# A change to a kernel

A Trainium2 kernel in raw Bass. Each change is traced through the code before it is run; then its result is given, and at the end why.

## The inputs

The reference program's inputs, by name, type and shape:

~~~text
x: float32 [64, 64, 128]
ctx_1024: float32 [64, 64, 128]
mask_BxS2_ik1: int32 [64, 64]
L0_attn_W_qkv: float32 [384, 128]
L0_attn_W_proj: float32 [128, 128]
L0_xattn_Wq: float32 [128, 128]
L0_xattn_bq: float32 [128]
L0_xattn_Wk: float32 [128, 128]
L0_xattn_bk: float32 [128]
L0_xattn_Wv: float32 [128, 128]
L0_xattn_bv: float32 [128]
L0_xattn_Wo: float32 [128, 128]
L0_xattn_bo: float32 [128]
L0_xattn_temperature: float32 [16, 1, 1]
L0_ffn_router_w: float32 [8, 128]
L0_ffn_router_b: float32 [8]
L0_ffn_gate_w: float32 [8, 512, 128]
L0_ffn_up_w: float32 [8, 512, 128]
L0_ffn_down_w: float32 [8, 128, 512]
L1_attn_Wq: float32 [128, 1024]
L1_attn_Wk: float32 [128, 1024]
L1_attn_Wv: float32 [128, 1024]
L1_attn_Wo: float32 [1024, 128]
L1_attn_bo: float32 [128]
L1_ffn_clip_x: float32 [1]
L1_ffn_clip_down: float32 [1]
L1_ffn_w_gate: float32 [352, 128]
L1_ffn_w_up: float32 [352, 128]
L1_ffn_w_down: float32 [128, 352]
~~~

## The kernel

This version passes the check below. Parts that the changes do not touch are left out, as marked.

~~~python
from contextlib import ExitStack
import numpy as np
import concourse.bass as bass
from concourse import mybir
P = 128
B, T, C = 64, 64, 128
NU = B * T // P
H = 16
D0 = C // H
EPS = 1e-5
NEG = -1e30
F32 = mybir.dt.float32
# ... lines 13 to 17 left out
AX = mybir.AxisListType
# ... lines 19 to 34 left out
    for blk in range(n_blocks - 3, n_blocks):
# ... lines 36 to 43 left out
    for blk in range(n_blocks - 3, n_blocks):
# ... lines 45 to 65 left out
    for blk in range(n_blocks):
# ... lines 67 to 70 left out
    for blk in range(2):
# ... lines 72 to 75 left out
    for blk in range(n_blocks - 2, n_blocks):
        step(blk, blk % 2, prev=True, nxt=n_blocks - 1 - blk)
    epilogue()
def narrow_attention_phase(nc, k):
    UB = 4
    NB = NU // UB
    ALL = 2 * NB
    BB = 2 * UB
    TOK = UB * P
# ... lines 85 to 90 left out
    with ExitStack() as ctx:
        def sb(name, shape, dt=F32):
            return ctx.enter_context(nc.sbuf_tensor(f"n_{name}", shape, dt))
        def ps(name, shape):
            return ctx.enter_context(nc.psum_tensor(f"n_{name}_ps", shape, F32))
        def sem(name):
            return nc.alloc_semaphore(f"n_{name}")
# ... lines 98 to 134 left out
        G_ps = ps("G", [P, 512])
# ... lines 136 to 233 left out
        def _(sp):
# ... lines 235 to 271 left out
            for q in kept:
                sp.wait_ge(q, NB // 2 * 16)
# ... lines 274 to 325 left out
        def _(pe):
# ... lines 327 to 331 left out
            def project_k(nb, p, rel):
# ... lines 333 to 337 left out
                nc.tensor.matmul(G_ps[:], wk[cross][:], src, start=True, stop=True).then_inc(k_ps, 1)
            def project_q(nb):
                pe.wait_ge(kT_ready, nb + 1)
                nc.tensor.matmul(G_ps[:], wq[is_cross(nb)][:], xnT[:], start=True, stop=True).then_inc(q_ps, 1)
# ... lines 342 to 492 left out
        def _(act):
            def evacuate_xT(nb):
# ... lines 495 to 497 left out
                nc.scalar.activation(xnT[:], G_ps[:], ACT.Copy).then_inc(xnT_ready, 1)
            def evacuate_k(nb):
# ... lines 500 to 502 left out
                if is_cross(nb):
                    nc.scalar.activation(KT[:], G_ps[:], ACT.Identity, bias=bk[:, 0:1]).then_inc(kT_ready, 1)
                else:
                    nc.scalar.activation(KT[:], G_ps[:], ACT.Copy).then_inc(kT_ready, 1)
            def evacuate_q(nb, p):
# ... lines 508 to 515 left out
                else:
                    nc.scalar.activation(QT[:, p, :], G_ps[:], ACT.Copy).then_inc(qT_ready, 1)
            def evacuate_v(nb, p):
# ... lines 519 to 521 left out
                for r in range(2):
                    half = slice(64 * r, 64 * r + 64)
# ... lines 524 to 526 left out
            def evacuate_oT(blk):
# ... lines 528 to 530 left out
                nc.scalar.activation(OT[:], G_ps[:], ACT.Copy).then_inc(oT_ready, 1)
            def normalise2(nb):
# ... lines 533 to 537 left out
                for u in range(UB):
                    last = nc.scalar.activation(xn2[:, i % 2, u, :], k.X[:, i * UB + u, :], ACT.Identity,
                                                bias=centre2[:, u:u + 1], scale=rstd2[:, u:u + 1])
                last.then_inc(xn2_ready, 1)
            def evacuate_x2T(nb, bank):
# ... lines 543 to 546 left out
                nc.scalar.activation(x2T[:], bank, ACT.Copy).then_inc(x2T_ready, 1)
            def keep_logits(nb, bank):
                i = nb - NB
                act.wait_ge(l_ps, i + 1)
                nc.scalar.activation(k.LG[:, i * UB:(i + 1) * UB, :], bank[:, 0:UB * NE].rearrange("p (u e) -> p u e", e=NE),
                                     ACT.Copy).then_inc(l_ready, 1)
            def exponentials(blk, u):
                act.wait_ge(d_ready, blk * UB + u + 1)
                nc.scalar.activation(E[:, u % 2, :], E[:, u % 2, :], ACT.Exp,
                                     scale=1.0 if is_cross(blk) else float(D0) ** -0.5).then_inc(e_ready, 1)
            def evacuate_e(blk, u):
# ... lines 558 to 561 left out
                nc.scalar.activation(ET[:, u % 2, :], ET_ps[:], ACT.Copy).then_inc(et_ready, 1)
            def prologue():
# ... lines 564 to 570 left out
                for dst, staged, _ in narrowed[0:2]:
                    nc.scalar.activation(dst[:], staged[:], ACT.Copy).then_inc(causal_ready, 1)
# ... lines 573 to 582 left out
            def step(blk, p, prev, nxt):
                cross = is_cross(blk)
                routed = cross and blk >= NB + 2
                for u in range(UB):
                    if isinstance(blk, int) and blk == NB - 2 and u == 1:
                        act.wait_ge(bias_ps, 1)
                        nc.scalar.activation(bias_row[:], PV_ps[:, 0:C], ACT.Copy).then_inc(bias_ready, 1)
# ... lines 590 to 622 left out
        def _(dve):
            def statistics(nb):
# ... lines 625 to 636 left out
                nc.vector.tensor_scalar(var_eps[:], mv[:, :, 1], EPS, None, ALU.add).then_inc(var_ready, 1)
# ... lines 638 to 645 left out
            def subtract_max(blk, u):
# ... lines 647 to 649 left out
                nc.vector.tensor_reduce(row_max[:, u % 2, :], src, AX.X, ALU.max).then_inc(max_done, 1)
# ... lines 651 to 656 left out
            def normalise_o(blk, u, p):
# ... lines 658 to 664 left out
                nc.vector.tensor_tensor(O[:, p, u, :].rearrange("p (j r e) -> p j r e", j=PAIRS, r=2),
                                        pv[:, :, 0:2 * D0].rearrange("p j (r e) -> p j r e", r=2),
                                        rsum[:].rearrange("p (j r) -> p j r", r=2).unsqueeze(3)
                                        .broadcast_to([P, PAIRS, 2, D0]), ALU.mult).then_inc(o_ready, 1)
# ... lines 669 to 675 left out
            def statistics2(nb):
# ... lines 677 to 686 left out
                nc.vector.tensor_scalar(var2_eps[:], mv2[:, :, 1], EPS, None, ALU.add).then_inc(var2_ready, 1)
            def centres2(nb):
# ... lines 689 to 692 left out
                nc.vector.scalar_tensor_tensor(out=centre2[:], in0=mv2[:, :, 0], scalar=-1.0, in1=rstd2[:],
                                               op0=ALU.mult, op1=ALU.mult).then_inc(centre2_ready, 1)
            def add_residual(blk):
# ... lines 696 to 699 left out
                nc.vector.tensor_tensor(x, G_ps[:].rearrange("p (u c) -> p u c", u=UB), x, ALU.add).then_inc(x_done, 1)
            def query_tables():
# ... lines 702 to 704 left out
                nc.vector.tensor_scalar(qscale[:], temp[:], float(D0) ** -0.5, None, ALU.mult).then_inc(q_tables, 1)
                dve.wait_ge(q_tables, 2)
                nc.vector.tensor_scalar(qbias[:], bq[:], qscale[:, 0:1], None, ALU.mult).then_inc(q_tables, 1)
# ... lines 708 to 748 left out
    def sb(name, shape, dt=F32):
        return ctx.enter_context(nc.sbuf_tensor(f"a1_{name}", shape, dt))
# ... lines 751 to 772 left out
    def sb(name, shape, dt=F32):
        return ctx.enter_context(nc.sbuf_tensor(f"m0_{name}", shape, dt))
# ... lines 775 to 797 left out
def plan_phase(nc, k):
# ... lines 799 to 805 left out
    with ExitStack() as ctx:
        def sb(name, shape, dt=F32):
            return ctx.enter_context(nc.sbuf_tensor(f"p_{name}", shape, dt))
        def ps(name):
            return ctx.enter_context(nc.psum_tensor(f"p_{name}_ps", [P, 512], F32))
        def sem(name):
            return nc.alloc_semaphore(f"p_{name}")
# ... lines 813 to 887 left out
        def _(dve):
# ... lines 889 to 909 left out
            tt(chosen[:, 0:N].rearrange("p (u e) -> p u e", e=NE), hot[:, 0], hot[:, 1], ALU.add).then_inc(chosen_ready, 1)
# ... lines 911 to 924 left out
            ts(base_rows[:], base[:], float(P), None, ALU.mult).then_inc(chain, 1)
# ... lines 926 to 929 left out
            nc.vector.tensor_reduce(expert_col[:], past[:], AX.X, ALU.add).then_inc(column_ready, 1)
# ... lines 931 to 940 left out
            def hot_ones(i, u, q, wait_for):
                if wait_for is not None:
                    dve.wait_ge(placed, wait_for)
                ts(row_hot[:, q], row_no[:], row_f[:, i, bass.ds(u, 1)], None, ALU.is_equal)
                ts(tile_hot[:, q], tile_no[:], tile_f[:, i, bass.ds(u, 1)], token_no[:, 0, bass.ds(u, 1)],
                   ALU.is_equal, ALU.mult).then_inc(hot_ready, 1)
# ... lines 947 to 956 left out
def expert_phase(nc, k):
# ... lines 958 to 963 left out
    with ExitStack() as ctx:
        def sb(name, shape, dt=F32):
            return ctx.enter_context(nc.sbuf_tensor(f"e_{name}", shape, dt))
        def ps(name):
            return ctx.enter_context(nc.psum_tensor(f"e_{name}_ps", [P, 512], F32))
        def sem(name):
            return nc.alloc_semaphore(f"e_{name}")
# ... lines 971 to 979 left out
        G_ps = [ps(f"G{i}") for i in range(2)]
        U_ps = [ps(f"U{i}") for i in range(2)]
# ... lines 982 to 988 left out
        silu_ready = sem("silu_ready")
# ... lines 990 to 992 left out
        y_ready = sem("y_ready")
        stored = [sem("stored0"), sem("stored1")]
# ... lines 995 to 1007 left out
        def _(sp):
            def body(t, j, left):
                p = j % 2
                wait_here(sp, y_ready, t + 1, passed)
                sp.dma_start(k.slot_out[bass.ds(t * P, P), :], y[:, p, :]).then_inc(stored[p], 16)
                if isinstance(t, int) and t == Q - 1:
                    for dst, name in k.wide_constants:
                        sp.dma_start(dst[:], k.d[name]).then_inc(k.wide_in, 16)
            tiles(sp, body)
            for p, q in enumerate(stored):
                sp.wait_ge(q, (NT + 1 - p) // 2 * 16)
        @block.scalar
        def _(act):
            def fetch(t, p):
# ... lines 1022 to 1025 left out
                nc.scalar.activation(up_here[:, p, :], up_w[:, bass.ds(e * F, F)], ACT.Copy).then_inc(w_here, 1)
# ... lines 1027 to 1029 left out
            def body(t, j, left):
# ... lines 1031 to 1034 left out
                nc.scalar.activation(silu[:, p, :], G_ps[p][:], ACT.Silu).then_inc(silu_ready, 1)
# ... lines 1036 to 1038 left out
            for nb in range(2):
                nc.scalar.activation(k.where[:, nb], k.slots[:, :, nb * 2:nb * 2 + 2], ACT.Copy).then_inc(k.where_ready, 1)
        @block.tensor
        def _(pe):
# ... lines 1043 to 1060 left out
            def down(t, j, e):
                p = j % 2
                pe.wait_ge(hT_ready, t + 1)
                if later(t, 2):
                    pe.wait_ge(y_ready, t - 1)
                for c in range(FC):
                    mm = nc.tensor.matmul(Y_ps[p][:, 0:C], hT[:, p, c * P:(c + 1) * P], down_w[:, bass.ds(e * F + c * C, C)],
                                          start=(c == 0), stop=(c == FC - 1))
                mm.then_inc(y_done, 1)
# ... lines 1070 to 1084 left out
        def _(dve):
# ... lines 1086 to 1090 left out
            def output(t, p):
                dve.wait_ge(y_done, t + 1)
                if later(t, 2):
                    dve.wait_ge(stored[p], (t // 2) * 16)
                nc.vector.tensor_copy(y[:, p, :], Y_ps[p][:, 0:C]).then_inc(y_ready, 1)
# ... lines 1096 to 1099 left out
            def body(t, j, left):
# ... lines 1101 to 1105 left out
                dve.wait_ge(silu_ready, t + 1)
# ... lines 1107 to 1109 left out
                nc.vector.tensor_tensor(hT[:, p, :], U_ps[p][:], silu[:, p, :], ALU.mult).then_inc(hT_ready, 1)
# ... lines 1111 to 1122 left out
def wide_attention_phase(nc, k):
    UB = 2
    NB = NU // UB
    BB = 2 * UB
    TOK = UB * P
    D1 = 64
    G = H // 4
# ... lines 1130 to 1134 left out
    with ExitStack() as ctx:
        def sb(name, shape, dt=F32):
            return ctx.enter_context(nc.sbuf_tensor(f"{n}_{name}", shape, dt))
        def ps(name, shape):
            return ctx.enter_context(nc.psum_tensor(f"{n}_{name}_ps", shape, F32))
        def sem(name):
            return nc.alloc_semaphore(f"{n}_{name}")
# ... lines 1142 to 1168 left out
        S_ps = ps("S", [P, GH, 512])
        setup = sem("setup")
# ... lines 1171 to 1210 left out
        def _(pool):
# ... lines 1212 to 1249 left out
            def prologue():
                nc.gpsimd.memset(minus_half[:], -0.5).then_inc(setup, 1)
# ... lines 1252 to 1254 left out
                pool.wait_ge(setup, 1)
# ... lines 1256 to 1282 left out
        def _(pe):
# ... lines 1284 to 1320 left out
            def scores(blk, g):
# ... lines 1322 to 1328 left out
                for h in range(GH):
                    half = slice(64 * (h % 2), 64 * (h % 2) + 64)
# ... lines 1331 to 1411 left out
        def _(act):
            def normalise(nb):
# ... lines 1414 to 1416 left out
                for u in range(UB):
                    last = nc.scalar.activation(xn[:, u, :], k.X[:, nb * UB + u, :], ACT.Identity,
                                                bias=centre[:, u:u + 1], scale=rstd[:, u:u + 1])
                last.then_inc(xn_ready, 1)
            def keep_xT(nb):
# ... lines 1422 to 1424 left out
                nc.scalar.activation(xnT_v[:], xnT[:], ACT.Copy).then_inc(xnT_v_ready, 1)
# ... lines 1426 to 1433 left out
            def evacuate_v(blk, g):
# ... lines 1435 to 1438 left out
                nc.scalar.activation(V[:, g % 2].rearrange("p b e -> p (b e)"), V_ps, ACT.Copy).then_inc(v_ready, 1)
            def exponentials(blk, g):
                act.wait_ge(d_ready, blk * G + g + 1)
                nc.scalar.activation(E[:, g % 2, :], E[:, g % 2, :], ACT.Exp, scale=SCALE).then_inc(e_ready, 1)
            def evacuate_e(blk, g):
# ... lines 1444 to 1447 left out
                nc.scalar.activation(ET[:, g % 2, :], KE_ps[:], ACT.Copy).then_inc(et_ready, 1)
            def evacuate_o(blk, g):
# ... lines 1450 to 1453 left out
                nc.scalar.activation(OT[:, g % 2].rearrange("p u j t -> p u (j t)"), VQ_ps[:, :, 0:2 * P], ACT.Copy)\
                    .then_inc(ot_ready, 1)
            def slots_of(nb, p):
# ... lines 1457 to 1459 left out
                nc.scalar.activation(where[:, p], k.slots[:, :, bass.ds(nb * UB, UB)], ACT.Copy).then_inc(where_ready, 1)
# ... lines 1461 to 1487 left out
        def _(dve):
            def combine(nb, i, p):
# ... lines 1490 to 1492 left out
                for u in range(UB):
                    x = k.X[:, nb * UB + u, :]
                    last = nc.vector.scalar_tensor_tensor(out=x, in0=expert_rows[:, p, i, u, :],
                                                          scalar=k.gates[:, i, bass.ds(nb * UB + u, 1)], in1=x,
                                                          op0=ALU.mult, op1=ALU.add)
                last.then_inc(combined, 1)
            def statistics(nb):
                wait_here(dve, combined, nb * 2 + 2, passed)
                for u in range(UB):
                    last = nc.vector.bn_stats(stats[:, u, :], k.X[:, nb * UB + u, :])
# ... lines 1503 to 1508 left out
                nc.vector.tensor_scalar(var_eps[:], mv[:, :, 1], EPS, None, ALU.add).then_inc(var_ready, 1)
            def centres(nb):
# ... lines 1511 to 1513 left out
                nc.vector.scalar_tensor_tensor(out=centre[:], in0=mv[:, :, 0], scalar=-1.0, in1=rstd[:],
                                               op0=ALU.mult, op1=ALU.mult).then_inc(centre_ready, 1)
            def products(bank, dst):
                src = bank.rearrange("p (r t) -> p r t", t=T)
                for i, table in enumerate((cos, sin)):
                    last = nc.vector.tensor_tensor(dst[:, i].rearrange("p a (b t) -> p (a b) t", t=T), src,
                                                   table[:].unsqueeze(1).broadcast_to([P, 2 * BB, T]), ALU.mult)
# ... lines 1521 to 1533 left out
            def subtract_max(blk, g):
# ... lines 1535 to 1538 left out
                nc.vector.tensor_reduce(top, src, AX.X, ALU.max).then_inc(max_ready, 1)
# ... lines 1540 to 1542 left out
                nc.vector.tensor_tensor(E[:, g % 2, :].rearrange("p (h u t) -> p h u t", u=UB, t=T), src,
                                        top.unsqueeze(3).broadcast_to([P, GH, UB, T]), ALU.subtract).then_inc(d_ready, 1)
            def reciprocals(blk, g):
                n_ = blk * G + g
                dve.wait_ge(e_ready, n_ + 1)
                nc.vector.tensor_reduce(row_sum[:, g % 2, :], E[:, g % 2, :].rearrange("p (j t) -> p j t", t=T), AX.X, ALU.add)\
# ... lines 1549 to 1553 left out
            def add_residual(blk):
                dve.wait_ge(x_biased, blk + 1)
                dve.wait_ge(y_ps, (blk + 1) * G)
                x = k.X[:, bass.ds(blk * UB, UB), :]
                nc.vector.tensor_tensor(x, Y_ps[:, 0:TOK].rearrange("p (u c) -> p u c", u=UB), x, ALU.add)\
# ... lines 1559 to 1597 left out
MAGIC = 1.5 * 2.0 ** 23
QMAX = 127.0
def tail_phase(nc, k):
    UB = 4
    NB = NU // UB
    BB = 2 * UB
    TOK = UB * P
    I = k.d["L1_ffn_w_down"].shape[1]
    NC = (I + P - 1) // P
    ROWS = [min(P, I - c * P) for c in range(NC)]
    LAST = ROWS[-1]
# ... lines 1609 to 1611 left out
    with ExitStack() as ctx:
        def sb(name, shape, dt=F32):
            return ctx.enter_context(nc.sbuf_tensor(f"{n}_{name}", shape, dt))
        def ps(name, shape, dt=F32):
            return ctx.enter_context(nc.psum_tensor(f"{n}_{name}_ps", shape, dt))
        def sem(name):
            return nc.alloc_semaphore(f"{n}_{name}")
        ctxT = sb("ctxT", [P, AHEAD, TOK])
# ... lines 1620 to 1629 left out
        xnT = sb("xnT", [P, 2, TOK])
# ... lines 1631 to 1635 left out
        ET = sb("ET", [T, TOK])
# ... lines 1637 to 1641 left out
        wT = sb("wT", [P, 2, NC * P], BF16)
# ... lines 1643 to 1650 left out
        h_max = sb("h_max", [P, NB * NC])
        all_max = sb("all_max", [P, 4])
        scale = sb("scale", [P, 2])
        inv = sb("inv", [P, 2])
        gu_scale = sb("gu_scale", [P, 2 * NC])
        out_scale = sb("out_scale", [P, 1])
        out_row = sb("out_row", [P, C])
        tx = sb("tx", [P, 2, TOK])
        xq = sb("xq", [P, 2, TOK], BF16)
# ... lines 1660 to 1666 stand in the diff
        xT_ps = ps("xT", [P, 512])
        S_ps = [ps(f"S{i}", [P, 512]) for i in range(2)]
        ET_ps = ps("ET", [P, 512])
        PV_ps = [ps(f"PV{i}", [P, 512]) for i in range(2)]
        T_ps = [ps(f"T{i}", [P, 1024], BF16) for i in range(2)]
        G_ps = S_ps
        U_ps = [ET_ps, PV_ps[0]]
        D_ps = [xT_ps, PV_ps[1]]
# ... lines 1675 to 1677 left out
        setup = sem("setup")
# ... lines 1679 to 1718 left out
        g_ps = sem("g_ps")
        u_ps = sem("u_ps")
        silu_ready = sem("silu_ready")
        h_done = sem("h_done")
# ... lines 1723 to 1728 stand in the diff
        d_ps = sem("d_ps")
        y_scaled = sem("y_scaled")
        y_ready = sem("y_ready")
        stored = [sem("stored0"), sem("stored1")]
        N_WEIGHTS = 2 * NC + 2
        out_d = k.out.rearrange("(u r) t d -> (r t) u d", r=2)
        block = ctx.enter_context(nc.Block())
        def units(blk):
            return slice(blk * UB, (blk + 1) * UB)
        @block.sync
        def _(sp):
            def load_ctx(nb):
                p = nb % AHEAD
                if nb >= AHEAD:
                    sp.wait_ge(pv_ps, nb - AHEAD + 1)
                sp.dma_start(ctxT[:, p, :], d["ctxT"][:, nb * TOK:(nb + 1) * TOK]).then_inc(ctx_in[p], 16)
                sp.dma_start(ctxK[:, p, :, :], d["ctxK"][:, nb * BB:(nb + 1) * BB, :]).then_inc(ctx_in[p], 16)
            sp.dma_start(mask[:], d["mask"]).then_inc(mask_in, 16)
            load_ctx(0)
            for w, name in zip(w_rows, ("L1_ffn_w_gate", "L1_ffn_w_up")):
                for c in range(NC):
                    sp.dma_start(w[0:ROWS[c], c, :], d[name][c * P:c * P + ROWS[c], :]).then_inc(w_in, 16)
            sp.dma_start(w_down[:], d["L1_ffn_w_down"]).then_inc(w_in, 16)
# ... lines 1752 to 1763 stand in the diff
                pool.wait_ge(var_ready[s], nb + 1)
                if nb >= 1:
                    pool.wait_ge(xn_ready if s == 0 else XN_ready, nb)
                nc.gpsimd.tensor_tensor(rstd[s][:], var_eps[s][:], minus_half[:], ALU.pow).then_inc(rstd_ready[s], 1)
            def normalise_e(nb):
                pool.wait_ge(rsum_ready, nb + 1)
                e = E[:, nb % 2]
                nc.gpsimd.tensor_tensor(e, e, rsum[:, nb % 2, :].unsqueeze(2).broadcast_to([P, UB, T]), ALU.mult)\
                    .then_inc(en_ready, 1)
            def normalise(nb):
                pool.wait_ge(centre_ready[1], nb + 1)
                for u in range(UB):
                    last = nc.gpsimd.tensor_scalar(XN[:, nb * UB + u, :], k.X[:, nb * UB + u, :], rstd[1][:, u:u + 1],
                                                   centre[1][:, u:u + 1], ALU.mult, ALU.add)
                last.then_inc(XN_ready, 1)
            def quantise_x(blk):
                if blk >= 2:
                    pool.wait_ge(xq_ready, blk - 1)
                t = tx[:, blk % 2, :]
                nc.gpsimd.tensor_scalar(t, XN[:, units(blk), :].rearrange("p u c -> p (u c)"), inv[:, 0:1], MAGIC,
                                        ALU.mult, ALU.add).then_inc(tx_ready, 1)
                if blk >= 2:
# ... lines 1786 to 1797 stand in the diff
            power(0, 0)
            pool.wait_ge(rstd_ready[0], 1)
            for g, w in enumerate(w_rows):
                nc.gpsimd.memset(w[LAST:P, NC - 1, :], 1.0).then_inc(setup, 1)
# ... lines 1802 to 1809 stand in the diff
            for blk in range(NB):
                if blk >= 2:
                    normalise(blk - 2)
                if blk + 3 < NB:
# ... lines 1814 to 1816 left out
                if blk >= 1:
                    power(1, blk - 1)
            power(1, NB - 1)
            pool.wait_ge(scale_steps, 2)
# ... lines 1821 to 1827 stand in the diff
            def transpose_x(nb):
                pe.wait_ge(xn_ready, nb + 1)
                if nb >= 1:
                    pe.wait_ge(xnT_ready, nb)
# ... lines 1832 to 1834 left out
            def scores(nb):
# ... lines 1836 to 1845 left out
                for b in range(BB):
                    half = slice(64 * (b % 2), 64 * (b % 2) + 64)
                    mm = nc.tensor.matmul(bank[half, (b // 2) * T:(b // 2 + 1) * T], xnT[:, p, b * T:(b + 1) * T],
# ... lines 1849 to 1857 left out
            def weigh_values(blk):
# ... lines 1859 to 1861 left out
                for b in range(BB):
                    half = slice(64 * (b % 2), 64 * (b % 2) + 64)
                    mm = nc.tensor.matmul(PV_ps[blk % 2][half, (b // 2) * C:(b // 2 + 1) * C], ET[:, b * T:(b + 1) * T],
# ... lines 1865 to 1873 left out
            def transpose_weights():
# ... lines 1875 to 1878 left out
                for c in range(NC):
                    mm = nc.tensor.transpose(T_ps[1][0:ROWS[c], c * P:(c + 1) * P], wd_q[:, c * P:c * P + ROWS[c]], k.identb[:])
# ... lines 1881 to 1888 left out
            def gate_up(blk, chunks):
                pe.wait_ge(xqT_ready, blk + 1)
                for c in chunks:
                    n_ = blk * NC + c
# ... lines 1893 to 1909 stand in the diff
            transpose_x(0)
            pe.wait_ge(pad_ready, 1)
            scores(0)
            transpose_x(1)
# ... lines 1914 to 1928 left out
                    turn_xq(blk + 1)
                gate_up(blk, range(1, NC))
            whole_max(1)
            pe.wait_ge(scale_steps, 5)
# ... lines 1933 to 1940 stand in the diff
                act.wait_ge(centre_ready[s], nb + 1)
                if s == 0 and nb >= 2:
                    act.wait_ge(xnT_ps, nb - 1)
                for u in range(UB // 2 if s and nb == NB - 1 else UB):
                    dst = XN[:, nb * UB + u, :] if s else xn[:, nb % 2, u, :]
                    last = nc.scalar.activation(dst, k.X[:, nb * UB + u, :], ACT.Identity, bias=centre[s][:, u:u + 1],
                                                scale=rstd[s][:, u:u + 1])
                last.then_inc(XN_ready if s else xn_ready, 1)
            def evacuate_xT(nb):
# ... lines 1950 to 1952 left out
                nc.scalar.activation(xnT[:, nb % 2, :], xT_ps[:], ACT.Copy).then_inc(xnT_ready, 1)
            def exponentials(nb):
# ... lines 1955 to 1959 left out
                for u in range(UB):
                    last = nc.scalar.activation(E[:, p, u, :], S_ps[p][:, u * T:(u + 1) * T], ACT.Exp, bias=low[:, p, u:u + 1],
                                                scale=float(C) ** -0.5, accum_out=row_sum[:, p, u:u + 1])
                last.then_inc(e_ready, 1)
            def evacuate_e(blk):
# ... lines 1965 to 1967 left out
                nc.scalar.activation(ET[:], ET_ps[0:T, :], ACT.Copy).then_inc(et_ready, 1)
            def evacuate_weights():
                act.wait_ge(wt_ps, 1)
                nc.scalar.activation(wT[:].rearrange("p g n -> p (g n)"), T_ps[0][:, 0:2 * NC * P], ACT.Copy).then_inc(wt_ready, 1)
                act.wait_ge(wt_ps, 2)
                for c in range(NC):
                    last = nc.scalar.activation(wdT[0:ROWS[c], c, :], T_ps[1][0:ROWS[c], c * P:(c + 1) * P], ACT.Copy)
                last.then_inc(wt_ready, 1)
            def take_magic_x(blk):
# ... lines 1977 to 1982 left out
                nc.scalar.activation(xq[:, blk % 2, :], tx[:, blk % 2, :], ACT.Copy, bias=-MAGIC).then_inc(xq_ready, 1)
            def evacuate_xq(blk):
# ... lines 1985 to 1987 left out
                nc.scalar.activation(xqT[:, blk % 2, :], T_ps[blk % 2][:, 0:TOK], ACT.Copy).then_inc(xqT_ready, 1)
            def silu(blk, c):
                n_ = blk * NC + c
                r = n_ % 2
# ... lines 1992 to 2009 stand in the diff
            evacuate_xT(1)
            exponentials(0)
            normalise(0, 2)
            for blk in range(NB):
# ... lines 2014 to 2020 left out
                if blk == 0:
                    act.wait_ge(w_in, 16 * N_WEIGHTS)
                    nc.scalar.activation(sig[:], clip[:], ACT.Exp, scale=-1.0).then_inc(sig_exp, 1)
# ... lines 2024 to 2027 left out
            nc.scalar.activation(warm[:], k.ones_row[0:1, 0:1], ACT.Silu)
# ... lines 2029 to 2032 left out
            for blk in range(NB):
                silu(blk, 0)
                silu(blk, 1)
                if blk + 1 < NB:
                    evacuate_xq(blk + 1)
                silu(blk, 2)
# ... lines 2039 to 2052 stand in the diff
                if s:
                    dve.wait_ge(x_done, nb + 1)
                for u in range(UB):
                    last = nc.vector.bn_stats(stats[s][:, u, :], k.X[:, nb * UB + u, :])
                last.then_inc(stats_done[s], 1)
# ... lines 2058 to 2062 left out
                nc.vector.tensor_scalar(var_eps[s][:], mv[s][:, :, 1], EPS, None, ALU.add).then_inc(var_ready[s], 1)
            def centres(s, nb):
# ... lines 2065 to 2067 left out
                nc.vector.scalar_tensor_tensor(out=centre[s][:], in0=mv[s][:, :, 0], scalar=-1.0, in1=rstd[s][:],
                                               op0=ALU.mult, op1=ALU.mult).then_inc(centre_ready[s], 1)
            def maxima(nb):
# ... lines 2071 to 2073 left out
                nc.vector.tensor_reduce(row_max[:, p, :], src, AX.X, ALU.max).then_inc(max_done, 1)
# ... lines 2075 to 2077 left out
                nc.vector.tensor_scalar(low[:, p, :], row_max[:, p, :], -(float(C) ** -0.5), None, ALU.mult).then_inc(low_ready, 1)
# ... lines 2079 to 2084 left out
            def add_residual(blk):
                dve.wait_ge(pv_ps, blk + 1)
                x = k.X[:, units(blk), :]
                nc.vector.tensor_tensor(x, PV_ps[blk % 2][:].rearrange("p (u c) -> p u c", u=UB), x, ALU.add).then_inc(x_done, 1)
            def normalise_half():
                dve.wait_ge(centre_ready[1], NB)
                for u in range(UB // 2, UB):
                    last = nc.vector.tensor_scalar(XN[:, (NB - 1) * UB + u, :], k.X[:, (NB - 1) * UB + u, :], rstd[1][:, u:u + 1],
                                                   centre[1][:, u:u + 1], ALU.mult, ALU.add)
                last.then_inc(XN_half, 1)
            def magnitude_x(nb):
                dve.wait_ge(XN_ready, nb + 1)
                nc.vector.tensor_reduce(x_max[:, nb:nb + 1], XN[:, units(nb), :].rearrange("p u c -> p (u c)"),
                                        AX.X, ALU.max, apply_absolute_value=True).then_inc(xmax_done, 1)
            def weight_scales():
                dve.wait_ge(setup, 4)
                dve.wait_ge(w_in, 16 * N_WEIGHTS)
                for g in range(2):
                    nc.vector.tensor_reduce(w_max[:, g * NC:(g + 1) * NC], w_rows[g][:], AX.X, ALU.max, apply_absolute_value=True)
                nc.vector.tensor_reduce(w_max[:, 2 * NC:2 * NC + 1], w_down[:], AX.X, ALU.max, apply_absolute_value=True)\
                    .then_inc(w_steps, 1)
                dve.wait_ge(w_steps, 1)
                nc.vector.tensor_scalar(w_scale[:], w_max[:], 1.0 / QMAX, None, ALU.mult).then_inc(w_steps, 1)
                dve.wait_ge(w_steps, 2)
                nc.vector.reciprocal(w_inv[:], w_scale[:]).then_inc(w_inv_ready, 1)
            def sigmoids():
                dve.wait_ge(sig_exp, 1)
                nc.vector.tensor_scalar(sig[:], sig[:], 1.0, None, ALU.add).then_inc(sig_steps, 1)
                dve.wait_ge(sig_steps, 1)
                nc.vector.reciprocal(sig[:], sig[:]).then_inc(sig_steps, 1)
            def find_scale(i, maxima):
                nc.vector.tensor_reduce(all_max[:, 2 * i:2 * i + 1], maxima[:], AX.X, ALU.max).then_inc(local_max, 1)
                dve.wait_ge(max_row, i + 1)
                nc.vector.tensor_reduce(all_max[0:1, 2 * i + 1:2 * i + 2], xT_ps[0:1, 2 * P:3 * P], AX.X, ALU.max)\
                    .then_inc(top_ready, 1)
                dve.wait_ge(max_spread, i + 1)
                nc.vector.tensor_scalar(scale[:, i:i + 1], xT_ps[:, 3 * P:3 * P + 1], sig[:, i:i + 1], 1.0 / QMAX,
                                        ALU.mult, ALU.mult).then_inc(scale_steps, 1)
                dve.wait_ge(scale_steps, 2 * i + 1)
                nc.vector.reciprocal(inv[:, i:i + 1], scale[:, i:i + 1]).then_inc(scale_steps, 1)
                dve.wait_ge(scale_steps, 2 * i + 2)
            def quantise_first_x():
                nc.vector.tensor_scalar(tx[:, 0, :], XN[:, units(0), :].rearrange("p u c -> p (u c)"), inv[:, 0:1], MAGIC,
                                        ALU.mult, ALU.add).then_inc(first_tx_ready, 1)
            def clip_x(blk):
                if blk:
                    dve.wait_ge(tx_ready, blk)
                else:
                    dve.wait_ge(first_tx_ready, 1)
                t = tx[:, blk % 2, :]
# ... lines 2135 to 2173 stand in the diff
                    dve.wait_ge(wq_steps, 3 * g)
                nc.vector.tensor_tensor(w_t[:].rearrange("p (c n) -> p c n", n=C), w_rows[g][:],
                                        w_inv[:, g * NC:(g + 1) * NC].unsqueeze(2).broadcast_to([P, NC, C]), ALU.mult)\
                    .then_inc(wq_steps, 1)
                dve.wait_ge(wq_steps, 3 * g + 1)
                nc.vector.tensor_scalar(w_t[:], w_t[:], MAGIC, MAGIC - QMAX - 1.0, ALU.add, ALU.max).then_inc(wq_steps, 1)
                dve.wait_ge(wq_steps, 3 * g + 2)
                nc.vector.tensor_scalar(w_q[:, g].rearrange("p c n -> p (c n)"), w_t[:], MAGIC + QMAX, MAGIC,
                                        ALU.min, ALU.subtract).then_inc(wq_steps, 1)
            def quantise_down():
                dve.wait_ge(wq_steps, 6)
                t = w_t[:, 0:I]
                nc.vector.tensor_scalar(t, w_down[:], w_inv[:, 2 * NC:2 * NC + 1], MAGIC, ALU.mult, ALU.add).then_inc(wq_steps, 1)
                dve.wait_ge(wq_steps, 7)
                nc.vector.tensor_scalar(t, t, MAGIC - QMAX - 1.0, MAGIC + QMAX, ALU.max, ALU.min).then_inc(wq_steps, 1)
                dve.wait_ge(wq_steps, 8)
                nc.vector.tensor_scalar(wd_q[:], t, MAGIC, None, ALU.subtract).then_inc(wq_steps, 1)
# ... lines 2191 to 2195 left out
            nc.vector.tensor_scalar(pad[:], mask[:], 0.0, NEG, ALU.is_equal, ALU.mult).then_inc(pad_ready, 1)
# ... lines 2197 to 2240 left out
            nc.vector.tensor_scalar(gu_scale[:], w_scale[:, 0:2 * NC], scale[:, 0:1], None, ALU.mult).then_inc(gu_ready, 1)
            dve.wait_ge(gu_ready, 1)
            for blk in range(NB):
                hidden(blk)
            dve.wait_ge(hmax_done, NB * NC)
# ... lines 2246 to 2260 stand in the diff
    k.out = out
    with ExitStack() as ctx:
        def sb(name, shape, dt=F32):
            return ctx.enter_context(nc.sbuf_tensor(name, shape, dt))
        k.X = sb("X", [P, NU, C])
# ... lines 2266 to 2308 left out
def laid_out(inputs):
# ... lines 2310 to 2314 left out
    f["L1_ffn_clips"] = np.broadcast_to(np.stack([a["L1_ffn_clip_x"], a["L1_ffn_clip_down"]], 1), (P, 2))
# ... lines 2316 to 2351 left out
~~~

## The check

Each version is built for the chip and then run in the instruction-level simulator with its race detector on. The run must end, and the outputs must be finite and agree with the reference within bounds. A version can fail by a data race, a semaphore race, a deadlock, NaN or inf, wrong values, a read of memory that it has not written, or a refusal by the build. The simulator fills memory that was never written with NaN and refuses most reads of bytes that still belong to an earlier tile.

## Change 1, to the kernel above

~~~diff
--- before.py
+++ after.py
@@ -1660,7 +1660,6 @@
         xqT = sb("xqT", [P, 2, TOK], BF16)
         act_g = sb("act_g", [P, 2, TOK])
         HT = sb("HT", [P, NC, NB * TOK])
-        th = sb("th", [P, 2, NC * TOK])
         hq = sb("hq", [P, 2, NC * TOK], BF16)
         y = sb("y", [P, 2, TOK])
         warm = sb("warm", [1, 1])
@@ -1723,6 +1722,7 @@
         hmax_done = sem("hmax_done")
         row_ps = sem("row_ps")
         row_ready = sem("row_ready")
+        first_th_ready = sem("first_th_ready")
         th_ready = [sem(f"th_ready{i}") for i in range(2)]
         clipped = sem("clipped")
         hq_ready = sem("hq_ready")
@@ -1752,12 +1752,17 @@
             sp.dma_start(clip[:], d["L1_ffn_clips"]).then_inc(w_in, 16)
             for nb in range(1, NB):
                 load_ctx(nb)
-            for blk in range(NB):
+            for blk in range(NB - 1):
                 sp.wait_ge(y_ready, blk + 1)
                 sp.dma_start(out_d[:, units(blk), :], y[:, blk % 2, :].rearrange("p (u c) -> p u c", c=C))\
                     .then_inc(stored[blk % 2], 16)
-            for q in stored:
-                sp.wait_ge(q, 16 * NB // 2)
+            for half in range(2):
+                sp.wait_ge(y_ready, NB + half)
+                us = slice((NB - 1) * UB + 2 * half, (NB - 1) * UB + 2 * half + 2)
+                sp.dma_start(out_d[:, us, :], y[:, (NB - 1) % 2, 2 * half * C:2 * (half + 1) * C]
+                             .rearrange("p (u c) -> p u c", c=C)).then_inc(stored[(NB - 1) % 2], 16)
+            sp.wait_ge(stored[0], 16 * NB // 2)
+            sp.wait_ge(stored[1], 16 * (NB // 2 + 1))
         @block.gpsimd
         def _(pool):
             def power(s, nb):
@@ -1786,12 +1791,9 @@
                     pool.wait_ge(tx_ready, blk)
                     nc.gpsimd.tensor_scalar(t, t, MAGIC - QMAX - 1.0, MAGIC + QMAX, ALU.max, ALU.min).then_inc(tx_clipped[2], 1)
             def quantise_h(blk):
-                if blk >= 2:
-                    pool.wait_ge(hq_ready, blk - 1)
                 for c in range(1, NC):
-                    last = nc.gpsimd.tensor_scalar(th[0:ROWS[c], blk % 2, c * TOK:(c + 1) * TOK],
-                                                   HT[0:ROWS[c], c, blk * TOK:(blk + 1) * TOK], inv[0:ROWS[c], 1:2], MAGIC,
-                                                   ALU.mult, ALU.add)
+                    h = HT[:, c, blk * TOK:(blk + 1) * TOK]
+                    last = nc.gpsimd.tensor_scalar(h, h, inv[:, 1:2], MAGIC, ALU.mult, ALU.add)
                 last.then_inc(th_ready[1], 1)
             nc.gpsimd.memset(minus_half[:], -0.5).then_inc(setup, 1)
             pool.wait_ge(setup, 1)
@@ -1802,8 +1804,6 @@
                 pool.wait_ge(setup, g + 2)
             nc.gpsimd.memset(h_max[:], 0.0).then_inc(setup, 1)
             pool.wait_ge(setup, 4)
-            nc.gpsimd.memset(th[LAST:P, :, (NC - 1) * TOK:NC * TOK], 0.0).then_inc(setup, 1)
-            pool.wait_ge(setup, 5)
             power(0, 1)
             power(0, 2)
             normalise_e(0)
@@ -1821,7 +1821,7 @@
             for blk in range(1, NB):
                 quantise_x(blk)
             pool.wait_ge(scale_steps, 4)
-            for blk in range(NB):
+            for blk in range(1, NB):
                 quantise_h(blk)
         @block.tensor
         def _(pe):
@@ -1893,17 +1893,17 @@
                     r = n_ % 2
                     if n_ >= 2:
                         pe.wait_ge(h_done, n_ - 1)
-                    nc.tensor.matmul(G_ps[r][0:ROWS[c], :], wT[:, 0, c * P:c * P + ROWS[c]], xqT[:, blk % 2, :],
+                    nc.tensor.matmul(G_ps[r][:], wT[:, 0, c * P:(c + 1) * P], xqT[:, blk % 2, :],
                                      start=True, stop=True).then_inc(g_ps, 1)
-                    nc.tensor.matmul(U_ps[r][0:ROWS[c], :], wT[:, 1, c * P:c * P + ROWS[c]], xqT[:, blk % 2, :],
+                    nc.tensor.matmul(U_ps[r][:], wT[:, 1, c * P:(c + 1) * P], xqT[:, blk % 2, :],
                                      start=True, stop=True).then_inc(u_ps, 1)
-            def down(blk):
-                pe.wait_ge(hq_ready, blk + 1)
+            def down(blk, half=None):
+                pe.wait_ge(hq_ready, blk + 1 + (half or 0))
                 if blk >= 2:
                     pe.wait_ge(y_ready, blk - 1)
-                for u in range(UB):
+                for u in range(UB) if half is None else range(2 * half, 2 * half + 2):
                     for c in range(NC):
-                        mm = nc.tensor.matmul(D_ps[blk % 2][:, u * C:(u + 1) * C],
+                        mm = nc.tensor.matmul((G_ps[0] if half else D_ps[blk % 2])[:, u * C:(u + 1) * C],
                                               hq[0:ROWS[c], blk % 2, c * TOK + u * P:c * TOK + (u + 1) * P],
                                               wdT[0:ROWS[c], c, :], start=(c == 0), stop=(c == NC - 1))
                 mm.then_inc(d_ps, 1)
@@ -1933,8 +1933,10 @@
             nc.tensor.matmul(D_ps[0][:, 0:C], out_scale[:, 0:1].broadcast_to([P, P]), k.ident[:], start=True, stop=True)\
                 .then_inc(row_ps, 1)
             pe.wait_ge(row_ready, 1)
-            for blk in range(NB):
+            for blk in range(NB - 1):
                 down(blk)
+            for half in range(2):
+                down(NB - 1, half)
         @block.scalar
         def _(act):
             def normalise(s, nb):
@@ -1992,18 +1994,17 @@
                 act.wait_ge(g_ps, n_ + 1)
                 if n_ >= 2:
                     act.wait_ge(h_done, n_ - 1)
-                nc.scalar.activation(act_g[0:ROWS[c], r, :], G_ps[r][0:ROWS[c], :], ACT.Silu,
-                                     scale=gu_scale[0:ROWS[c], c:c + 1]).then_inc(silu_ready, 1)
+                nc.scalar.activation(act_g[:, r, :], G_ps[r][:], ACT.Silu, scale=gu_scale[:, c:c + 1]).then_inc(silu_ready, 1)
             def quantise_h(blk):
-                if blk >= 2:
-                    act.wait_ge(hq_ready, blk - 1)
-                nc.scalar.activation(th[:, blk % 2, 0:TOK], HT[:, 0, blk * TOK:(blk + 1) * TOK], ACT.Copy, bias=MAGIC,
-                                     scale=inv[:, 1:2]).then_inc(th_ready[0], 1)
-            def take_magic_h(blk):
+                h = HT[:, 0, blk * TOK:(blk + 1) * TOK]
+                nc.scalar.activation(h, h, ACT.Copy, bias=MAGIC, scale=inv[:, 1:2]).then_inc(th_ready[0], 1)
+            def take_magic_h(blk, a=0, b=TOK):
                 act.wait_ge(clipped, blk + 1)
                 if blk >= 2:
                     act.wait_ge(d_ps, blk - 1)
-                nc.scalar.activation(hq[:, blk % 2, :], th[:, blk % 2, :], ACT.Copy, bias=-MAGIC).then_inc(hq_ready, 1)
+                q = hq[:, blk % 2, :].rearrange("p (c t) -> p c t", t=TOK)
+                nc.scalar.activation(q[:, :, a:b], HT[:, :, blk * TOK + a:blk * TOK + b], ACT.Copy, bias=-MAGIC)\
+                    .then_inc(hq_ready, 1)
             normalise(0, 0)
             evacuate_xT(0)
             normalise(0, 1)
@@ -2039,14 +2040,15 @@
                 if blk + 2 < NB:
                     take_magic_x(blk + 2)
             act.wait_ge(scale_steps, 4)
-            quantise_h(0)
-            quantise_h(1)
+            for blk in range(3):
+                quantise_h(blk)
             take_magic_h(0)
-            for blk in range(NB):
+            for blk in range(1, NB - 1):
                 if blk + 2 < NB:
                     quantise_h(blk + 2)
-                if blk + 1 < NB:
-                    take_magic_h(blk + 1)
+                take_magic_h(blk)
+            take_magic_h(NB - 1, 0, TOK // 2)
+            take_magic_h(NB - 1, TOK // 2, TOK)
         @block.vector
         def _(dve):
             def statistics(s, nb):
@@ -2135,39 +2137,47 @@
                 nc.vector.tensor_scalar(t, t, MAGIC - QMAX - 1.0, MAGIC + QMAX, ALU.max, ALU.min).then_inc(tx_clipped[blk], 1)
             def hidden(blk):
                 def chunk(c):
-                    return HT[0:ROWS[c], c, blk * TOK:(blk + 1) * TOK]
+                    return HT[:, c, blk * TOK:(blk + 1) * TOK]
                 def magnitude(c):
                     n_ = blk * NC + c
                     dve.wait_ge(h_done, n_ + 1)
-                    nc.vector.tensor_reduce(h_max[0:ROWS[c], n_:n_ + 1], chunk(c), AX.X, ALU.max,
+                    nc.vector.tensor_reduce(h_max[0:ROWS[c], n_:n_ + 1], chunk(c)[0:ROWS[c], :], AX.X, ALU.max,
                                             apply_absolute_value=True).then_inc(hmax_done, 1)
                 for c in range(NC):
                     n_ = blk * NC + c
                     r = n_ % 2
                     dve.wait_ge(u_ps, n_ + 1)
                     dve.wait_ge(silu_ready, n_ + 1)
-                    nc.vector.scalar_tensor_tensor(out=chunk(c), in0=U_ps[r][0:ROWS[c], :],
-                                                   scalar=gu_scale[0:ROWS[c], NC + c:NC + c + 1],
-                                                   in1=act_g[0:ROWS[c], r, :], op0=ALU.mult, op1=ALU.mult).then_inc(h_done, 1)
+                    nc.vector.scalar_tensor_tensor(out=chunk(c), in0=U_ps[r][:], scalar=gu_scale[:, NC + c:NC + c + 1],
+                                                   in1=act_g[:, r, :], op0=ALU.mult, op1=ALU.mult).then_inc(h_done, 1)
                     if c > 0:
                         magnitude(c - 1)
                 magnitude(NC - 1)
+            def quantise_first_h():
+                h = HT[:, 1:NC, 0:TOK]
+                nc.vector.tensor_scalar(h, h, inv[:, 1:2], MAGIC, ALU.mult, ALU.add).then_inc(first_th_ready, 1)
             def clip_h(blk):
-                for c in range(2):
-                    dve.wait_ge(th_ready[c], blk + 1)
-                t = th[:, blk % 2, :]
+                dve.wait_ge(th_ready[0], blk + 1)
+                if blk:
+                    dve.wait_ge(th_ready[1], blk)
+                else:
+                    dve.wait_ge(first_th_ready, 1)
+                t = HT[:, :, blk * TOK:(blk + 1) * TOK]
                 nc.vector.tensor_scalar(t, t, MAGIC - QMAX - 1.0, MAGIC + QMAX, ALU.max, ALU.min).then_inc(clipped, 1)
-            def output(blk):
+            def output(blk, half=None):
                 p = blk % 2
-                dve.wait_ge(d_ps, blk + 1)
-                nc.vector.tensor_tensor(D_ps[p][:].rearrange("p (u c) -> p u c", c=C), D_ps[p][:].rearrange("p (u c) -> p u c", c=C),
-                                        out_row[:].unsqueeze(1).broadcast_to([P, UB, C]), ALU.mult).then_inc(y_scaled, 1)
+                h = half or 0
+                us = range(UB) if half is None else range(2 * half, 2 * half + 2)
+                cols = slice(us[0] * C, (us[-1] + 1) * C)
+                prod = (G_ps[0] if half else D_ps[p])[:, cols].rearrange("p (u c) -> p u c", c=C)
+                dve.wait_ge(d_ps, blk + 1 + h)
+                nc.vector.tensor_tensor(prod, prod, out_row[:].unsqueeze(1).broadcast_to([P, len(us), C]), ALU.mult)\
+                    .then_inc(y_scaled, 1)
                 if blk >= 2:
                     dve.wait_ge(stored[p], (blk // 2) * 16)
-                dve.wait_ge(y_scaled, blk + 1)
-                nc.vector.tensor_tensor(y[:, p, :].rearrange("p (u c) -> p u c", c=C),
-                                        D_ps[p][:].rearrange("p (u c) -> p u c", c=C), k.X[:, units(blk), :], ALU.add)\
-                    .then_inc(y_ready, 1)
+                dve.wait_ge(y_scaled, blk + 1 + h)
+                nc.vector.tensor_tensor(y[:, p, cols].rearrange("p (u c) -> p u c", c=C), prod,
+                                        k.X[:, blk * UB + us[0]:blk * UB + us[-1] + 1, :], ALU.add).then_inc(y_ready, 1)
             def quantise_rows(g):
                 dve.wait_ge(w_inv_ready, 1)
                 if g:
@@ -2246,15 +2256,18 @@
             find_scale(1, h_max)
             nc.vector.tensor_scalar(out_scale[:], w_scale[:, 2 * NC:2 * NC + 1], scale[:, 1:2], None, ALU.mult)\
                 .then_inc(scale_steps, 1)
+            quantise_first_h()
+            clip_h(0)
             dve.wait_ge(row_ps, 1)
             nc.vector.tensor_copy(out_row[:], D_ps[0][:, 0:C]).then_inc(row_ready, 1)
-            dve.wait_ge(setup, 5)
-            clip_h(0)
+            clip_h(1)
             dve.wait_ge(row_ready, 1)
-            for blk in range(NB):
-                if blk + 1 < NB:
-                    clip_h(blk + 1)
+            for blk in range(NB - 1):
+                if blk + 2 < NB:
+                    clip_h(blk + 2)
                 output(blk)
+            for half in range(2):
+                output(NB - 1, half)
 def decoder_kernel(nc, dram, out):
     k = Core()
     k.d = dram
~~~

### Trace

1. The hunks in order.
- `th` (SBUF) is deleted. Semaphore `first_th_ready` is added.
- SP: blocks 0..6 are stored as before. Block 7 is stored in two halves, and the final counts on `stored` change.
- Pool: `quantise_h` works in place on `HT`, loses its `hq_ready` wait and runs for blocks 1..7. The `th` memset and setup value 5 are removed.
- PE: gate/up matmuls produce all 128 rows in every chunk. `down` gains `half`, and half 1 goes to `G_ps[0]`.
- ACT: `silu` covers all rows, `quantise_h` is in place, and `take_magic_h` has a token range. The loop is re-ordered.
- DVE: `hidden` covers all rows. `quantise_first_h` is new, and `clip_h` and `output` are reworked. The final order changes.

2. Sizes. NU = 64·64/128 = 32, UB = 4, NB = 8 and TOK = 512. The calls `silu(blk, 0..2)` give NC = 3. `HT` is [128, 3, 4096] fp32. Space only shrinks, by 2·1536·4 = 12288 bytes per partition.

3. Are the padded rows LAST..127 of chunk 2 backed by written data?
- The matmul now reads `wT[:, g, 2P:3P]` in full. `evacuate_weights` writes `T_ps[0][:, 0:2 * NC * P]` to all of `wT`.
- Its source rows are the memset-1.0 rows of `w_rows`, quantised through `w_q` over all partitions. The transpose lines for gate and up are left out, but ACT already copies the whole range.
- `gu_scale[:]` comes from `w_scale[:, 0:2*NC]`, reduced over all partitions after `setup` 4, times `scale[:, 0:1]`, which is written on all partitions.
- `act_g[:, r, :]` is written by the widened `silu`, and `U_ps[r][:]` by the widened matmul. Hence every row of `HT` is written and finite.

4. Do the pad values leak into the result? A pad weight quantises to 127, a large but finite number. `magnitude` keeps `chunk(c)[0:ROWS[c], :]` and `h_max[0:ROWS[c], ...]`, so the maximum ignores pads. `down` contracts `hq[0:ROWS[c], ...]` with `wdT[0:ROWS[c], ...]`. The pads are clipped to ±127 and never contracted.

5. In-place `HT` writes against earlier readers. DVE's magnitude reads finish before `dve.wait_ge(hmax_done, NB * NC)`, and each of them waited on `h_done`. Only afterwards does `find_scale(1, h_max)` bring `scale_steps` to 3 and 4. Pool and ACT both wait for 4, so their writes follow every `hidden` write and every read. `inv[:, 1:2]` is the instruction that gives 4. `quantise_first_h` follows find_scale's own `wait_ge(scale_steps, 4)`. The same-engine hazard the Trainium skill describes for VectorE (a statistic read stale without a semaphore) is covered there.

6. Who quantises what?
- Block 0: ACT does chunk 0; DVE does chunks 1..2 and raises `first_th_ready` to 1.
- Blocks 1..7: ACT does chunk 0 (`th_ready[0]` reaches blk+1); Pool does chunks 1..2 (`th_ready[1]` reaches blk).
- `clip_h(0)` waits for 1 and `first_th_ready` 1. `clip_h(1)` waits for 2 and 1. `clip_h(7)` waits for 8 and 7.

Pool has one increment per block on its last chunk. Does that cover its chunk 1? The ScalarE/VectorE/GpSimdE queues are strict FIFO per the PSUM page, while the GPSIMD page says each Q7 core takes its instructions in turn and completion needs all eight cores. Each core thus ends chunk 1 before chunk 2, and the increment covers both.

7. Is `HT` ever accessed by two engines on one element without order? `clip_h(blk)` touches all chunks at tokens of blk, while Pool and ACT run on later blocks. The strided access spans their bytes but names none of them. ACT reads block blk only after `clipped` ≥ blk+1. There is no slot reuse, so the dropped `hq_ready` waits guarded only the removed buffer.

8. ACT order: quantise 0, 1, 2; magic 0. Then blk=1: quantise 3, magic 1. At blk=4: quantise 6, magic 4. At blk=5: quantise 7, magic 5. At blk=6: magic 6 only; then the two halves of 7. That is eight quantises. DVE: clip 0, out_row copy, clip 1; blk=0: clip 2, output 0; blk=5: clip 7, output 5; blk=6: output 6; two halves.

9. Can this cycle? DVE at clip k+2 has outputs through k-1 behind it. It needs ACT's quantise k+2, which sits behind magic k-1. That needs `clipped` ≥ k, already issued, and `d_ps` ≥ k-2, hence down(k-3), whose `y_ready` need is k-4. No edge returns. `clip_h(0)` before `row_ps` needs only ACT's quantise 0, and PE's row matmul needs only `scale_steps` 5, raised before it.

10. `hq` in block 7. Both halves wait for `clipped` 8 and `d_ps` ≥ 6, so down(5) has finished with slot 1. Half 0 writes tokens 0..255 of each chunk, with `hq_ready` 8; half 1 writes 256..511, with 9. `down(7, 0)` waits for 8 and reads `c*512 + {0..255}`; `down(7, 1)` waits for 9 and reads the rest. ACT's second half writes between PE's ranges, never on them.

11. PSUM of block 7. `down(7,0)` writes `D_ps[1]` columns 0..255 after `y_ready` ≥ 6, meaning output(5) is done. `down(7,1)` picks `G_ps[0]`, columns 256..511. Its previous content is gate chunk n=22, read by silu; that reader reached PE through `silu_ready`, `h_done`, `hmax_done`, `scale_steps` 5. Does DVE reading half 0 collide with PE writing half 1? They are different banks, `PV_ps[1]` and `S_ps[0]`. Each u group is complete before the next `start` clears the bits.

12. `output` halves. `d_ps` waits are 8 and 9, since seven blocks precede. `y_scaled` waits are 8 and 9, matching one increment per call. `prod` is [128, 2, 128] at columns 0:256 or 256:512, and `out_row` broadcasts to [P, 2, C]. X rows are 28:30 and 30:32. Only one PSUM tensor input stands in each instruction, and PSUM output is fp32.

13. Stores. `stored[1]` holds 48 after blocks 1, 3, 5. The half 0 wait for 48 precedes the half 0 store, which needs `y_ready` 8. Half 1 repeats the same wait: could the in-flight half 0 store fill it? DVE has already seen 48, so nothing new is decided. It writes `y[:, 1, 256:512]` while the store reads 0:256. Final waits: `stored[0]` 64 for blocks 0, 2, 4, 6; `stored[1]` 16·5 = 80, the total, which no partial arrival can reach.

14. Removed setup 5: the only printed wait for 5 went with it; the others ask for at most 4. Some dve lines (2197 to 2240) are left out and stay undecided. The ACT operand `q[:, :, a:b]` and `HT[:, :, ...]` are both [128, 3, n], partition dim first, which is legal.

15. Weighing. No count, bank or first read disagrees. The riskiest new access is the half 1 matmul into `G_ps[0]`, closed by `pe.wait_ge(scale_steps, 5)`; next is in-place `HT`, closed by `wait_ge(scale_steps, 4)` after the `hmax_done` wait. The forecast is that the version should pass.

Verdict before the run: it passes the check (chance of passing: 88 in 100).

### Result

The version passed the check. It also gave the right result on a Trainium2 chip.

## Why change 1 passed

A near version failed with a data race:

~~~text
PsumBankConflict: PSUM bank conflict (core 0): DVE READ(t1_PV1_ps) and the earlier PE WRITE(t1_PV1_ps) both use PSUM bank 5, partitions 0-31, and nothing orders them: the earlier instruction is PE instruction #8495 and engine DVE is only synchronized with PE instructions through #8489.
Prior Instruction I-11983 :  PE Matmult out=[dt.float32@t1_PV1_ps_set+384:[[512, 128], [1, 128]]] in=[dt.bfloat16@t1_wdT_set+256:[[384, 96], [1, 128]], dt.bfloat16@t1_hq_set+2944:[[3072, 96], [1, 128]]] start_tensor_calc=False stop_tensor_calc=True tile_size=(128, 128) tile_position=(0, 0)  update:S[t1_d_ps]++1
[cut]
~~~

From that version to this one:

~~~diff
--- before.py
+++ after.py
@@ -1904,5 +1904,5 @@
                 for u in range(UB) if half is None else range(2 * half, 2 * half + 2):
                     for c in range(NC):
-                        mm = nc.tensor.matmul(D_ps[blk % 2][:, u * C:(u + 1) * C],
+                        mm = nc.tensor.matmul((G_ps[0] if half else D_ps[blk % 2])[:, u * C:(u + 1) * C],
                                               hq[0:ROWS[c], blk % 2, c * TOK + u * P:c * TOK + (u + 1) * P],
                                               wdT[0:ROWS[c], c, :], start=(c == 0), stop=(c == NC - 1))
@@ -2170,5 +2170,5 @@
                 us = range(UB) if half is None else range(2 * half, 2 * half + 2)
                 cols = slice(us[0] * C, (us[-1] + 1) * C)
-                prod = D_ps[p][:, cols].rearrange("p (u c) -> p u c", c=C)
+                prod = (G_ps[0] if half else D_ps[p])[:, cols].rearrange("p (u c) -> p u c", c=C)
                 dve.wait_ge(d_ps, blk + 1 + h)
                 nc.vector.tensor_tensor(prod, prod, out_row[:].unsqueeze(1).broadcast_to([P, len(us), C]), ALU.mult)\
~~~

The easiest place to break is block 7. `down(NB - 1, 0)` and `down(NB - 1, 1)` are issued back to back. Nothing makes PE's half 1 wait for `output(NB - 1, 0)`: its `y_ready` wait asks only for 6, and `hq_ready` 9 comes from ACT.

The near version put both halves in `D_ps[1]`, which is `PV_ps[1]`. Its message shows the outcome. The PE write at `+384` is u = 3, c = 2, the last of half 1, and is PE #8495. DVE is synchronised through #8489. The difference of 6 is the 2 × 3 matmuls of half 1. DVE has therefore seen `d_ps` 8 but not 9, so the read is in a `tensor_tensor` of `output(NB - 1, 0)`; the message does not say which of the two. Disjoint columns do not help. The deciding rule is in the PSUM page of the Trainium skill and in the message: two engines must be ordered per bank and quadrant.

Here `(G_ps[0] if half else D_ps[blk % 2])` moves half 1 to `S_ps[0]`, and `prod` in `output` makes the same choice. The last old use of that bank, gate chunk n = 22, ends before `pe.wait_ge(scale_steps, 5)`, by way of `silu_ready`, `h_done` and `hmax_done`. DVE reaches the new bank only after `d_ps` 9.

The trace in hindsight. The forecast was right. Step 11 decided it: it asked whether DVE reading half 0 meets PE writing half 1 and closed this with the two banks, the very difference from the near version. Recounted: `hq_ready` 8 and 9, `d_ps` 8 and 9, `stored` 64 and 80, `scale_steps` 3, 4 and 5, n = 22 in `G_ps[0]`. Three details of the trace are false, though none changes the verdict. Step 4 says the pads are clipped to ±127, but the lower bound `MAGIC - QMAX - 1.0` gives -128 to 127. Step 7 says ACT reads block blk only after `clipped` ≥ blk+1; that holds for `take_magic_h`, while `quantise_h` reads chunk 0 of the block earlier, ordered before `clip_h` by `th_ready[0]`. Step 14 speaks of the only printed wait for `setup` 5, but there were two, `pool.wait_ge(setup, 5)` and `dve.wait_ge(setup, 5)`, and the diff removes both.

Steps 3 and 14 touched left-out lines: the gate and up transposes, and part of the DVE body. The pass settles, for the simulator, that the padded rows are written and that no hidden wait still asks for `setup` 5. The chip gave the right result too.

To carry over. When a final matmul block is split in two so that VectorE can read one half while TensorE writes the other, check that the halves lie in different PSUM banks, or that a wait orders them, and that the borrowed bank's last reader is ordered before the new write.
